# A change to a kernel

A Trainium2 kernel in raw Bass. Each change is traced through the code before it is run; then its result is given, and at the end why.

## The inputs

From the reference program:

~~~python
kernel_name = 'mk_flamingo_gated_d1_seqx_r8_191c3a'
~~~

The reference program's inputs, by name, type and shape:

~~~text
x: float32 [64, 128, 128]
ctx_1024: float32 [64, 77, 128]
g_xattn: float32 [1]
g_ffn: float32 [1]
L0_xattn_wq: float32 [128, 128]
L0_xattn_wk: float32 [128, 128]
L0_xattn_wv: float32 [128, 128]
L0_ffn_Wr: float32 [128, 8]
L0_ffn_br: float32 [8]
L0_ffn_W1: float32 [8, 128, 256]
L0_ffn_b1: float32 [8, 256]
L0_ffn_W2: float32 [8, 256, 128]
L0_ffn_b2: float32 [8, 128]
~~~

## The kernel

This version passes the check below. Parts that the changes do not touch are left out, as marked.

~~~python
from contextlib import ExitStack
import concourse.bass as bass
from concourse import mybir
ALU = mybir.AluOpType
ACT = mybir.ActivationFunctionType
AXIS_X = mybir.AxisListType.X
F32 = mybir.dt.float32
BF16 = mybir.dt.bfloat16
U32 = mybir.dt.uint32
I32 = mybir.dt.int32
EPS = 1e-5
CHUNKS = (8, 12, 12, 12, 12)
DENSE = 8
MAX_LAG = 8
SCORE_LAG = 13
OUT_LAG = 14
ROUTER_LAG = 20
def upper(ap):
    return ap.bitcast(BF16).rearrange("p (n t) -> p n t", t=2)[:, :, 1]
def clip(n, top):
    return max(0, min(n, top))
def flamingo_kernel(nc, x, ctx_t, g_xattn, g_ffn, w_att_t, w_router, b_router, w1, b1, w2, b2, out):
    B, S, D = x.shape
    NG, _, KEYS4 = ctx_t.shape
    NB = B // NG
    KEYS = KEYS4 // NB
    HEADS, DEPTH = 16, D // 16
    PER = 4
    HG = HEADS // PER
    ROWS = 128 // PER
    E = w_router.shape[1]
    HID = w1.shape[1] // E
    HC = HID // 128
    VW = DEPTH + 1
    WIDE = NB * S
    SCALE = 1.0 / float(DEPTH) ** 0.5
    assert S == 128 and D == 128 and NB == 4 and E == 8
    NC = len(CHUNKS)
    SEQ0 = [sum(CHUNKS[:c]) for c in range(NC)]
    QUADS = [(2 * n + 8) // 4 for n in CHUNKS]
    TILES = [4 * q for q in QUADS]
    QUAD0 = [sum(QUADS[:c]) for c in range(NC)]
    NQ = sum(QUADS)
    NMAX, TMAX = max(CHUNKS), max(TILES)
    SB, G0 = sum(CHUNKS), sum(CHUNKS) // NB
    assert SB + DENSE == B and all(n % NB == 0 for n in CHUNKS) and DENSE == 2 * NB
    CHUNK_OF = [c for c, n in enumerate(CHUNKS + (DENSE,)) for _ in range(n)]
    SEQ0.append(SB)
    CHUNK_OF_QUAD = [c for c in range(NC) for _ in range(QUADS[c])]
    LAST_ATT = B + OUT_LAG
    ROUTED = [SEQ0[c] + CHUNKS[c] - NB + ROUTER_LAG for c in range(NC)]
    RANKED = [t + 2 for t in ROUTED]
    PLACED = [t + 5 for t in ROUTED]
    SCATTER_AT, QUAD_AT, ADD_AT = [], [], []
    t = 0
    while len(ADD_AT) < SB:
        late = t >= LAST_ATT
        for _ in range(3 if late else 2):
            last = QUAD0[CHUNK_OF[len(ADD_AT)]] + QUADS[CHUNK_OF[len(ADD_AT)]] - 1 if len(ADD_AT) < SB else NQ
            if len(SCATTER_AT) < SB and PLACED[CHUNK_OF[len(SCATTER_AT)]] < t:
                SCATTER_AT.append(t)
            elif len(QUAD_AT) > last and QUAD_AT[last] + 3 <= t:
                ADD_AT.append(t)
        if len(QUAD_AT) < NQ and t not in RANKED:
            c = CHUNK_OF_QUAD[len(QUAD_AT)]
            whole = SEQ0[c] + CHUNKS[c]
            if len(SCATTER_AT) >= whole and SCATTER_AT[whole - 1] + (2 if late else 4) <= t:
                QUAD_AT.append(t)
        t += 1
    GATHERED = [ADD_AT[b // NB * NB + NB - 1] for b in range(SB)]
    SUM_AT = [GATHERED[b] + (2 if GATHERED[b] >= LAST_ATT else 4 + b % NB // 2) for b in range(SB)]
    assert SUM_AT == sorted(SUM_AT)
    GATED_ALL = B - NB + ROUTER_LAG
    DENSE_AT = []
    t = GATED_ALL + 1
    while len(DENSE_AT) < DENSE // NB * E:
        DENSE_AT.append(t)
        t += 2 if t < QUAD_AT[-1] else 1
    STORE_AT = [SUM_AT[NB * g + NB - 1] + 2 for g in range(G0)] + [DENSE_AT[E - 1] + 2, DENSE_AT[2 * E - 1] + 2]
    SLOTS = max(STORE_AT) + 1
    with ExitStack() as stack:
        def sb(name, shape, dt=F32):
            return stack.enter_context(nc.sbuf_tensor(name, shape, dt))
        def sem(name):
            return stack.enter_context(nc.semaphore(name))
# ... lines 86 to 90 left out
        w1_lo = sb("w1_lo", [128, E * HID], BF16)
        w2_sb = sb("w2_sb", [128, E * HC * D])
        wr_sb = sb("wr_sb", [128, E])
        br_sb = sb("br_sb", [128, E])
        b1_cols = sb("b1_cols", [128, E * HC])
        b2_split = sb("b2_split", [96, E * HID], BF16)
        ones_b = sb("ones_b", [96, 128], BF16)
# ... lines 98 to 106 left out
        upto_one = sb("upto_one", [128, E, E])
        tile_rows = sb("tile_rows", [128, NMAX])
        tile_no = sb("tile_no", [128, TMAX])
        xs_all = sb("xs_all", [128, B, D])
# ... lines 111 to 127 left out
        o_rden = sb("o_rden", [128, HEADS])
        o_norm = sb("o_norm", [128, HEADS, DEPTH])
        stats2 = sb("stats2", [128, 6])
        mv2 = [sb(f"mv2_{i}", [128, NB, 2]) for i in range(2)]
        ve2 = [sb(f"ve2_{i}", [128, NB]) for i in range(2)]
        rstd2 = [sb(f"rstd2_{i}", [128, NB]) for i in range(2)]
        xn2 = sb("xn2", [128, NB, D])
        xT2 = sb("xT2", [128, WIDE])
        rows = [sb(f"rows{i}", [128, NMAX, 2 * D], BF16) for i in range(2)]
        logits = sb("logits", [128, NMAX, E])
        best = [sb(f"best{k}", [128, NMAX]) for k in range(2)]
        is_best = [sb(f"is_best{k}", [128, NMAX, E]) for k in range(2)]
        ranked = [sb(f"ranked{k}", [128, NMAX, E]) for k in range(2)]
        rank_no = [sb(f"rank_no{k}", [128, NMAX]) for k in range(2)]
        chosen = [sb(f"chosen{k}", [128, NMAX, E]) for k in range(2)]
        masked = sb("masked", [128, NMAX, E])
        both = sb("both", [128, NMAX + 1, E], BF16)
        gap = sb("gap", [128, NMAX])
        gap_exp = sb("gap_exp", [128, NMAX])
        gap_one = sb("gap_one", [128, NMAX])
        gap_inv = sb("gap_inv", [128, NMAX])
        gate = [[sb(f"gate{k}_{i}", [128, NMAX]) for i in range(4)] for k in range(2)]
        gate_all = sb("gate_all", [128, DENSE, E])
        more_rows = sb("more_rows", [128, E, NMAX])
        n_tiles = sb("n_tiles", [128, E])
        tile_end_parts = sb("tile_end_parts", [128, E, E])
        tile_end = sb("tile_end", [128, E])
        row0 = sb("row0", [128, E])
        place = sb("place", [128, NMAX, E])
        placed = [sb(f"placed{k}", [128, NMAX, E]) for k in range(2)]
        at_f = [sb(f"at_f{k}", [128, NMAX]) for k in range(2)]
        at = [[sb(f"at{k}_{i}", [128, NMAX], U32) for i in range(4)] for k in range(2)]
        past = sb("past", [128, TMAX, E])
        past_sum = sb("past_sum", [128, TMAX])
        tile_w = [sb(f"tile_w{i}", [128, TMAX], I32) for i in range(2)]
        tile_b = [sb(f"tile_b{i}", [128, TMAX], I32) for i in range(2)]
        xsT = [sb(f"xsT{i}", [128, 2, 512], BF16) for i in range(3)]
        hidden = sb("hidden", [128, 4, 2, HC, 128])
        ys = [sb(f"ys{i}", [128, 4, D]) for i in range(2)]
        back = [sb(f"back{k}", [128, 16, D]) for k in range(2)]
        dense_rows = q_hl
        dense_hidden = [q_st[i][:].rearrange("p h n -> p (h n)").bitcast(F32).rearrange("p (m n) -> p m n", m=HC)
                        for i in range(2)]
        q_dram = [nc.dram_tensor(f"q_dram{i}", [128, 4, WIDE], BF16).ap() for i in range(2)]
        k_dram = [nc.dram_tensor(f"k_dram{i}", [ROWS, 4, HG, KEYS4], BF16).ap() for i in range(2)]
        nm_dram = [nc.dram_tensor(f"nm_dram{i}", [128 // 2, S], BF16).ap() for i in range(2)]
        xs_dram = [nc.dram_tensor(f"xs_dram{i}", [TMAX * 128, 2 * D], BF16).ap() for i in range(2)]
        ys_dram = [nc.dram_tensor(f"ys_dram{i}", [TMAX * 128, D], F32).ap() for i in range(2)]
        flat = "p a b -> p (a b)"
        b2_rows, b2_rest = (back[k][:].rearrange(flat)[0:96, 0:E * D] for k in range(2))
        def bank(name):
            return stack.enter_context(nc.psum_tensor(name, [128, 512], F32))
# ... lines 180 to 187 left out
        def per(name, n):
            return [sem(f"{name}{i}") for i in range(n)]
        s_wa, s_gin, s_w = sem("attention_weights_loaded"), sem("gates_loaded"), sem("expert_weights_loaded")
        s_bias = sem("biases_loaded")
# ... lines 192 to 195 left out
        s_gall = sem("gates_of_all_experts_step")
        p_dhid, p_dy = sem("pe_dense_hidden"), sem("pe_dense_y")
        s_x = per("x_loaded", NG)
        s_ctx = per("ctx_loaded", 2)
# ... lines 200 to 202 left out
        s_clear = per("rows_of_tiles_cleared", 2)
        s_scat = per("rows_scattered", NC)
        s_xs = per("tiles_loaded", 3)
        s_yst = per("outputs_stored", 2)
# ... lines 207 to 218 left out
        s_rt, s_gexp, s_place = sem("routing_step"), sem("gap_exp_made"), sem("places_of_experts_made")
        s_relu, s_ys, s_half, s_sum = sem("hidden_made"), sem("ys_made"), sem("first_output_added"), sem("second_output_added")
        p_k, p_xT1, p_q, p_v, p_nm = (sem("pe_" + n) for n in ("k", "xT1", "q", "v", "max_turned"))
        p_max, p_st, p_pv, p_oT = (sem("pe_" + n) for n in ("max_scores", "scores", "values", "o_turned"))
        p_xT2, p_rt, p_rank, p_hid, p_y = (sem("pe_" + n) for n in ("xT2", "router", "ranks", "hidden", "y"))
        CHOSEN, BOTH, GATED, ROUTE = 12, 14, 18, 33
        FILLS = 12
        SIZES = CHUNKS + (DENSE,)
        def active(s):
            return 0 <= s < B
        def group_on(g):
            return 0 <= g < NG
        def place_of(b):
            c = CHUNK_OF[b]
            return c, b - SEQ0[c]
        def quads_at(s):
            return [q for q in range(NQ) if QUAD_AT[q] == s]
        def quads_before(s):
            return len([q for q in range(NQ) if QUAD_AT[q] < s])
        def ranks_before(s):
            return len([c for c in range(NC) if RANKED[c] < s])
        def max_to(b, h):
            return (max_bank, score_bank[0], score_bank[1], y_bank)[h] if b < NB else max_bank
        def dense_before(s):
            return len([n for n in range(len(DENSE_AT)) if DENSE_AT[n] < s])
        def two_banks(q):
            return QUAD_AT[q] >= GATED_ALL
        def dense_at(s):
            return [n for n in range(len(DENSE_AT)) if DENSE_AT[n] == s]
        def slots(slot):
            for t in range(SLOTS):
                slot(t)
        block = stack.enter_context(nc.Block())
        @block.sync
        def _(sp):
            x_g = x.rearrange("(g i) s d -> g s i d", i=NB)
            out_g = out.rearrange("(g i) s d -> g s i d", i=NB)
            def load_x(g):
                sp.dma_start(xs_all[:, NB * g:NB * (g + 1), :], x_g[g]).then_inc(s_x[g], 16)
            def load_ctx(g):
                if g >= 2:
                    sp.wait_ge(p_v, g - 1)
                sp.dma_start(ctx_in[g % 2][:], ctx_t[g]).then_inc(s_ctx[g % 2], 16)
            def store_k(g):
                sp.wait_ge(s_klo, g + 1)
                if g >= 2:
                    sp.wait_ge(s_kst[(g - 2) % 3], 16 * PER * ((g - 2) // 3 + 1))
                for t, half in ((0, 0), (2, 0), (1, 1)):
                    sp.dma_start(k_dram[g % 2][:, t, :, :].rearrange("p h n -> h p n"), k_hl[g % 2][:, half, :]
                                 ).then_inc(s_kw[g % 2], 16)
# ... lines 269 to 282 left out
            def store_q(g):
                sp.wait_ge(s_qlo, g + 1)
                if g >= 2:
                    sp.wait_ge(s_qst[(g - 2) % 3], 16 * ((g - 2) // 3 + 1))
                sp.dma_start(q_dram[g % 2][:, 0:2, :], q_hl[g % 2][:, 0:1, :].to_broadcast(
                    [128, 2, WIDE])).then_inc(s_qw[g % 2], 16)
                sp.dma_start(q_dram[g % 2][:, 2, :], q_hl[g % 2][:, 1, :]).then_inc(s_qw[g % 2], 16)
            def stack_q(g):
                sp.wait_ge(s_qw[g % 2], 32 * (g // 2 + 1))
                if g >= 3:
                    sp.wait_ge(p_st, HG * NB * (g - 2))
                sp.dma_start(q_st[g % 3][:], q_dram[g % 2].rearrange("(h p) t n -> (p t) h n", h=HG)
                             ).then_inc(s_qst[g % 3], 16)
            def store_max(g, half):
                sp.wait_ge(s_nmT, 2 * g + half + 1)
                sp.dma_start(nm_dram[half], nmT[:]).then_inc(s_nw[half], 16)
            def stack_max(g, half):
                sp.wait_ge(s_nw[half], 16 * (g + 1))
                sp.dma_start(q_st[g % 3][3::16, :, half * 2 * S:(half + 1) * 2 * S],
                             nm_dram[half].rearrange("(a h i) q -> a h (i q)", a=2 * PER, h=HG)).then_inc(s_nst[half][g % 3], 16)
            def load_tiles(q):
                c = CHUNK_OF_QUAD[q]
                sp.wait_ge(s_scat[c], 32 * CHUNKS[c])
                if q >= 3:
                    sp.wait_ge(p_hid, 2 * (q - 2))
                first = 512 * (q - QUAD0[c])
                for h in range(2):
                    sp.dma_start(xsT[q % 3][:, h, :], xs_dram[c % 2][first:first + 512, h * D:(h + 1) * D],
                                 transpose=True).then_inc(s_xs[q % 3], 16)
            def store_out(g):
                if g < G0:
                    sp.wait_ge(s_sum, NB * (g + 1))
                else:
                    sp.wait_ge(s_dsum, NB * E * (g - G0 + 1))
                sp.dma_start(out_g[g], xs_all[:, NB * g:NB * (g + 1), :]).then_inc(s_out, 16)
# ... lines 318 to 352 left out
        def _(pe):
            mm = nc.tensor.matmul
            def seq_cut(b, width):
                return slice((b % NB) * width, (b % NB + 1) * width)
            def project_k(g):
                pe.wait_ge(s_ctx[g % 2], 16 * (g // 2 + 1))
                if g >= 4:
                    pe.wait_ge(s_xT2, clip(g - 3, NG))
                elif g >= 1:
                    pe.wait_ge(s_v, g)
                mm(group_bank[:, 0:KEYS4], wk_sb, ctx_in[g % 2][:], start=True, stop=True).then_inc(p_k, 1)
            def turn_x1(g):
                pe.wait_ge(s_klo, g + 1)
                pe.wait_ge(s_xn1, NB * (g + 1))
                for i in range(NB):
                    last = nc.tensor.transpose(group_bank[:, i * S:(i + 1) * S], xn1[:, i, :], ident[:])
                last.then_inc(p_xT1, 1)
            def project_q(g):
                pe.wait_ge(s_xT1, g + 1)
                mm(group_bank[:], wq_sb, xT1[:], start=True, stop=True).then_inc(p_q, 1)
            def project_v(g):
                pe.wait_ge(s_qlo, g + 1)
                for i in range(NB):
                    last = mm(group_bank[0:KEYS, i * D:(i + 1) * D], ctx_in[g % 2][:, i * KEYS:(i + 1) * KEYS], wv_sb,
                              start=True, stop=True, skip_group_check=True)
                last.then_inc(p_v, 1)
            def turn_x2(g):
                pe.wait_ge(s_v, clip(g + 4, NG))
                if g + 4 > NG:
                    pe.wait_ge(s_xT2, g)
                pe.wait_ge(s_xn2, NB * (g + 1))
                for i in range(NB):
                    last = nc.tensor.transpose(group_bank[:, i * S:(i + 1) * S], xn2[:, i, :], ident[:])
                last.then_inc(p_xT2, 1)
# ... lines 387 to 399 left out
            def turn_max(g, half):
                pe.wait_ge(s_nm, 2 * (2 * g + half + 1))
                b = NB * (g + 2) + 2 * half + 1 - OUT_LAG
                if active(b):
                    pe.wait_ge(s_onorm, b + 1)
                nc.tensor.transpose(o_bank[:].bitcast(BF16)[0:64, 0:S], nm_hl[:].rearrange("p j t c -> p (j t c)"),
                                    ident_b[:]).then_inc(p_nm, 1)
            def scores(b, h):
                g = b // NB
                if b % NB == 0 and h == 0:
                    pe.wait_ge(s_nst[0][g % 3], 16 * (g // 3 + 1))
                if b % NB == 2 and h == 0:
                    pe.wait_ge(s_nst[1][g % 3], 16 * (g // 3 + 1))
                if HG * b + h >= 2:
                    pe.wait_ge(s_exp, HG * b + h - 1)
                for j in range(PER):
                    last = mm(score_bank[h % 2][0:KEYS, j * S:(j + 1) * S], k_st[g % 3][:, h, b % NB, j, :],
                              q_st[g % 3][:, h, seq_cut(b, S)], start=True, stop=True, skip_group_check=True)
                last.then_inc(p_st, 1)
# ... lines 419 to 431 left out
            def turn_o(b, t):
                pe.wait_ge(s_oT, b + 1)
                if t % NB == 0 and group_on(t // NB - 3):
                    pe.wait_ge(s_nmT, 2 * (t // NB - 2))
                if t % NB == 2 and group_on(t // NB - 2):
                    pe.wait_ge(s_nmT, 2 * (t // NB - 2) + 1)
                if b:
                    pe.wait_ge(s_onorm, b)
                for h in range(HG):
                    last = nc.tensor.transpose(o_bank[:, h * S:(h + 1) * S], oT[:, h * S:(h + 1) * S], ident[:])
                last.then_inc(p_oT, 1)
            def route(g, t):
                if g == 0:
                    pe.wait_ge(s_bias, 16 * 3)
                pe.wait_ge(s_max, clip(HG * (t - MAX_LAG) + 2, HG * B))
                if g:
                    pe.wait_ge(s_logit, g)
                pe.wait_ge(s_xT2, g + 1)
                for i in range(NB):
                    last = mm(max_bank[:, router_out][:, i * E:(i + 1) * E], xT2[:, i * S:(i + 1) * S], wr_sb[:],
                              start=True, stop=True, skip_group_check=True)
                last.then_inc(p_rt, 1)
            def ranks(c):
                n = CHUNKS[c]
                pe.wait_ge(s_rt, ROUTE * c + BOTH)
                if quads_before(RANKED[c]):
                    pe.wait_ge(s_ys, quads_before(RANKED[c]))
                o = y_bank[:, 0:(n + 1) * E]
                mm(o, before_b[:], both[:, 0:n + 1, :].rearrange("p n e -> p (n e)"), start=True, stop=False,
                   skip_group_check=True)
                for k in range(n):
                    last = mm(o[:, (k + 1) * E:], ones_sq[:], both[:, k:k + 1, :].to_broadcast([128, n - k, E]),
                              start=False, stop=(k == n - 1), skip_group_check=True)
                last.then_inc(p_rank, 1)
            held = {}
            def name_weights(q):
                c = CHUNK_OF_QUAD[q]
                at_tile = 4 * (q - QUAD0[c])
                if at_tile == 0:
                    pe.wait_ge(s_rt, ROUTE * (c + 1))
                _, held[q] = nc.values_load_multi_w_load_instructions(
                    tile_w[c % 2][0:1, at_tile:at_tile + 4], engines=[mybir.EngineType.PE], min_val=0,
                    max_val=(E - 1) * HID, skip_runtime_bounds_check_because="DVE clamps the expert's number to 0..7")
            def hidden_part(q, half):
# ... lines 476 to 490 left out
                for t in range(2 * half, 2 * half + 2):
                    w = held[q][t]
                    cut = slice(t * 128, (t + 1) * 128)
                    for m in range(HC):
# ... lines 495 to 498 left out
                        last = mm(o, w_hi[:, at_w], tiles[:, 1, cut], start=False, stop=True, skip_group_check=True)
                last.then_inc(p_hid, 1)
            def rows_out(q):
                pe.wait_ge(s_relu, 2 * q + 2)
# ... lines 503 to 515 left out
            def dense_units(n):
# ... lines 517 to 521 left out
                if n:
                    pe.wait_ge(s_drelu, HC * n)
                w_hi = upper(w1_sb[:])
                for m in range(HC):
# ... lines 526 to 530 left out
                    mm(score_bank[m][:], w_hi[:, cut], dense_rows[g % 2][:, 1, :], start=False, stop=True,
                       skip_group_check=True).then_inc(p_dhid, 1)
            def dense_out(n):
                e = n % E
                to = (oT_bank, o_bank)[n % 2]
                pe.wait_ge(s_drelu, HC * (n + 1))
                if n == 0:
                    pe.wait_ge(s_oT, B)
# ... lines 539 to 543 left out
                for i in range(NB):
                    o = to[:, i * D:(i + 1) * D]
                    mm(o, ones_b[:], b2_split[:, e * HID:e * HID + D], start=True, stop=False, skip_group_check=True)
                    for m in range(HC):
                        last = mm(o, dense_hidden[n % 2][:, m, i * S:(i + 1) * S],
                                  w2_sb[:, (e * HC + m) * D:(e * HC + m + 1) * D], start=False, stop=(m == HC - 1),
                                  skip_group_check=True)
                last.then_inc(p_dy, 1)
            def slot(t):
                u, r = t // NB, t % NB
# ... lines 554 to 613 left out
        def _(act):
            copy = nc.scalar.copy
            def clear_k(i):
                copy(k_st[i][:].rearrange("p h i j k -> p (h i) (j k)"), zeros_b[:, None, 0:KEYS4].to_broadcast(
                    [128, HG * NB, KEYS4])).then_inc(s_kzero, 1)
            def turned_max(g, half):
                k = 2 * g + half
                act.wait_ge(p_nm, k + 1)
                if k:
                    act.wait_ge(s_nw[(k - 1) % 2], 16 * ((k - 1) // 2 + 1))
                copy(nmT[:], o_bank[:].bitcast(BF16)[0:64, 0:S]).then_inc(s_nmT, 1)
            def output_rows(b):
                act.wait_ge(p_pv, HG * (b + 1))
                if b:
                    act.wait_ge(p_oT, b)
                copy(oT[:], oT_bank[:]).then_inc(s_oT, 1)
            def exp_scores(b, h):
                act.wait_ge(p_st, HG * b + h + 1)
                if b:
                    act.wait_ge(p_pv, HG * (b - 1) + h + 1)
                nc.scalar.activation(probs[h][:], score_bank[h % 2][0:KEYS, :], ACT.Exp, scale=SCALE).then_inc(s_exp, 1)
            def k_high(g):
                act.wait_ge(p_k, g + 1)
                if g >= 2:
                    act.wait_ge(s_kw[g % 2], 48 * (g // 2))
                copy(k_hl[g % 2][:, 0, :], group_bank[:, 0:KEYS4]).then_inc(s_khi, 1)
            def q_high(g):
                act.wait_ge(p_q, g + 1)
                if g >= 2:
                    act.wait_ge(s_qw[g % 2], 32 * (g // 2))
                copy(q_hl[g % 2][:, 0, :], group_bank[:]).then_inc(s_qhi, 1)
            def turned_x1(g):
                act.wait_ge(p_xT1, g + 1)
                if g:
                    act.wait_ge(p_q, g)
                copy(xT1[:], group_bank[:]).then_inc(s_xT1, 1)
            def v_columns(g):
                act.wait_ge(p_v, g + 1)
                if g == 0:
                    act.wait_ge(s_fill, FILLS)
                if g >= 3:
                    act.wait_ge(p_pv, HG * NB * (g - 2))
                copy(v_cols[g % 3][:, :, :, 0:DEPTH], group_bank[0:KEYS, :].rearrange(
                    "p (i h d) -> p i h d", i=NB, h=HEADS)).then_inc(s_v, 1)
            def turned_x2(g):
                act.wait_ge(p_xT2, g + 1)
                if g:
                    act.wait_ge(p_rt, g)
                copy(xT2[:], group_bank[:]).then_inc(s_xT2, 1)
            def rows_high(g):
                c, i = place_of(NB * g)
                act.wait_ge(s_xn2, NB * (g + 1))
                if i == 0 and c < 2:
                    act.wait_ge(s_b2s, 5)
                if i == 0 and c >= 2:
                    act.wait_ge(s_scat[c - 2], 32 * CHUNKS[c - 2])
                copy(rows[c % 2][:, i:i + NB, 0:D], xn2[:]).then_inc(s_rhi, 1)
            held = {}
            def name_biases(q):
                c = CHUNK_OF_QUAD[q]
                at_tile = 4 * (q - QUAD0[c])
                if at_tile == 0:
                    act.wait_ge(s_rt, ROUTE * (c + 1))
                if q == 0:
                    act.wait_ge(s_b1c, 16)
                _, held[q] = nc.values_load_multi_w_load_instructions(
                    tile_b[c % 2][0:1, at_tile:at_tile + 4], engines=[mybir.EngineType.Activation], min_val=0,
                    max_val=(E - 1) * HC, skip_runtime_bounds_check_because="DVE clamps the expert's number to 0..7")
            def relu(q, half):
                k = 2 * q + half
                act.wait_ge(p_hid, k + 1)
                if q >= 2:
                    act.wait_ge(p_y, q - 1)
# ... lines 687 to 694 left out
            def outputs(q):
                act.wait_ge(p_y, q + 1)
                if q >= 2:
                    act.wait_ge(s_yst[q % 2], 16 * (q // 2))
                copy(ys[q % 2][:].rearrange("p t d -> p (t d)"), y_bank[:]).then_inc(s_ys, 1)
            def store_y(q):
                c = CHUNK_OF_QUAD[q]
                act.wait_ge(s_ys, q + 1)
                if q == QUAD0[c] and c >= 2:
                    for g in range(SEQ0[c - 2] // NB, SEQ0[c - 1] // NB):
                        act.wait_ge(s_back[g], 16 * 2 * NB)
                first = 512 * (q - QUAD0[c])
                act.dma_start(ys_dram[c % 2][first:first + 512, :].rearrange(
                    "(t p) w -> p t w", p=128), ys[q % 2][:]).then_inc(s_yst[q % 2], 16)
            def gap_exponent(c):
                n = SIZES[c]
                act.wait_ge(s_rt, ROUTE * c + CHOSEN)
                nc.scalar.activation(gap_exp[:, 0:n], gap[:, 0:n], ACT.Exp).then_inc(s_gexp, 1)
            def b2_part(k):
                halves = b2_split[:].rearrange("p (e t d) -> p e t d", e=E, t=2)[:, :, 0, :]
                r = slice(32 * k, 32 * k + 1)
                part = (upper(b2_rows[r, :]), upper(b2_rest[r, :]), b2_rows[r, :])[k]
                act.wait_ge(s_fill, FILLS)
                act.wait_ge(s_b2s, 2)
                copy(halves[r], part.rearrange("p (e d) -> p e d", e=E)).then_inc(s_b2s, 1)
            def dense_rows_high(g):
                act.wait_ge(s_xT2, g + 1)
                act.wait_ge(s_qw[g % 2], 32 * (NG // 2))
                copy(dense_rows[g % 2][:, 0, :], xT2[:]).then_inc(s_dhi, 1)
            def dense_relu(n):
                for m in range(HC):
                    j = (n % E) * HC + m
                    act.wait_ge(p_dhid, HC * n + m + 1)
                    if n >= 2:
                        act.wait_ge(p_dy, n - 1)
                    if n == 0 and m == 0:
                        act.wait_ge(s_b1c, 16)
                    nc.scalar.activation(dense_hidden[n % 2][:, m, :], score_bank[m][:], ACT.Relu,
                                         bias=b1_cols[:, j:j + 1]).then_inc(s_drelu, 1)
# ... lines 734 to 819 left out
        def _(dve):
            V = nc.vector
            def stats1_of(b):
                dve.wait_ge(s_x[b // NB], 16)
                if b:
                    dve.wait_ge(s_mv1, b)
                V.bn_stats(stats1[:], xs_all[:, b, :]).then_inc(s_bn1, 1)
            def mean_var1(b):
                g, i = b // NB, b % NB
                dve.wait_ge(s_bn1, b + 1)
                if i == 0 and g >= 2:
                    dve.wait_ge(s_xn1, NB * (g - 1))
                V.bn_aggr(mv1[g % 2][:, i, :], stats1[:]).then_inc(s_mv1, 1)
            def var_eps1(g):
                dve.wait_ge(s_mv1, NB * (g + 1))
                if g >= 2:
                    dve.wait_ge(s_rstd1, g - 1)
                V.tensor_scalar_add(ve1[g % 2][:], mv1[g % 2][:, :, 1], EPS).then_inc(s_ve1, 1)
            def normed1(g):
                dve.wait_ge(s_rstd1, g + 1)
                if g:
                    dve.wait_ge(p_xT1, g)
                for i in range(NB):
                    V.tensor_scalar(xn1[:, i, :], xs_all[:, NB * g + i, :], mv1[g % 2][:, i, 0:1],
                                    rstd1[g % 2][:, i:i + 1], ALU.subtract, ALU.mult).then_inc(s_xn1, 1)
            def stats2_of(b):
                dve.wait_ge(s_x1, b + 1)
                if b:
                    dve.wait_ge(s_mv2, b)
                V.bn_stats(stats2[:], xs_all[:, b, :]).then_inc(s_bn2, 1)
            def mean_var2(b):
                g, i = b // NB, b % NB
                dve.wait_ge(s_bn2, b + 1)
                if i == 0 and g >= 2:
                    dve.wait_ge(s_xn2, NB * (g - 1))
                V.bn_aggr(mv2[g % 2][:, i, :], stats2[:]).then_inc(s_mv2, 1)
            def var_eps2(g):
                dve.wait_ge(s_mv2, NB * (g + 1))
                if g >= 2:
                    dve.wait_ge(s_rstd2, g - 1)
                V.tensor_scalar_add(ve2[g % 2][:], mv2[g % 2][:, :, 1], EPS).then_inc(s_ve2, 1)
            def normed2(g):
                dve.wait_ge(s_rstd2, g + 1)
                if g:
                    dve.wait_ge(p_xT2, g)
                    dve.wait_ge(s_rlo, clip(g, G0))
                for i in range(NB):
                    V.tensor_scalar(xn2[:, i, :], xs_all[:, NB * g + i, :], mv2[g % 2][:, i, 0:1],
                                    rstd2[g % 2][:, i:i + 1], ALU.subtract, ALU.mult).then_inc(s_xn2, 1)
            def rows_low(g):
                c, i = place_of(NB * g)
                dve.wait_ge(s_rhi, g + 1)
                V.tensor_tensor(rows[c % 2][:, i:i + NB, D:2 * D], xn2[:], rows[c % 2][:, i:i + NB, 0:D],
                                ALU.subtract).then_inc(s_rlo, 1)
            def k_low(g):
                dve.wait_ge(s_khi, g + 1)
                V.tensor_tensor(k_hl[g % 2][:, 1, :], group_bank[:, 0:KEYS4], k_hl[g % 2][:, 0, :],
                                ALU.subtract).then_inc(s_klo, 1)
            def q_low(g):
                dve.wait_ge(s_qhi, g + 1)
                V.tensor_tensor(q_hl[g % 2][:, 1, :], group_bank[:], q_hl[g % 2][:, 0, :],
                                ALU.subtract).then_inc(s_qlo, 1)
            def head_max(b, h):
                g, i = b // NB, b % NB
                dve.wait_ge(p_max, HG * b + h + 1)
                if i % 2 == 0 and h == 0 and g:
                    dve.wait_ge(s_nm, 2 * (2 * g - 1 + i // 2))
                V.tensor_reduce(neg_max[:, i // 2, :, h, i % 2], max_to(b, h)[:, 0:PER * KEYS].rearrange(
                    "p (j k) -> p j k", j=PER), AXIS_X, ALU.max, negate=True).then_inc(s_max, 1)
            def max_halves(g, half):
                maxes = neg_max[:, half].rearrange("p j h i -> p (j h i)")
                hi = upper(maxes).rearrange("p (j c) -> p j c", j=PER)
                dve.wait_ge(s_max, HG * (NB * g + 2 * half + 2))
                if 2 * g + half:
                    dve.wait_ge(p_nm, 2 * g + half)
                V.tensor_copy(nm_hl[:, :, 0, :], hi).then_inc(s_nm, 1)
                V.tensor_tensor(nm_hl[:, :, 1, :], maxes.rearrange("p (j c) -> p j c", j=PER), hi,
                                ALU.subtract).then_inc(s_nm, 1)
            def heads_normed(b):
                heads = o_bank[:].rearrange("p (h v) -> p h v", h=HEADS)
                dve.wait_ge(p_oT, b + 1)
                if b:
                    dve.wait_ge(s_onorm, b)
                V.reciprocal(o_rden[:], heads[:, :, DEPTH]).then_inc(s_rden, 1)
                dve.wait_ge(s_rden, b + 1)
                if b:
                    dve.wait_ge(s_x1, b)
                V.tensor_tensor(o_norm[:], heads[:, :, 0:DEPTH], o_rden[:].unsqueeze(2).to_broadcast(
                    [128, HEADS, DEPTH]), ALU.mult).then_inc(s_onorm, 1)
            def add_attention(b):
                if b == 0:
                    dve.wait_ge(s_tanh, 1)
                dve.wait_ge(s_xn1, NB * (b // NB + 1))
                dve.wait_ge(s_onorm, b + 1)
                V.scalar_tensor_tensor(out=xs_all[:, b, :], in0=o_norm[:].rearrange("p h d -> p (h d)"),
                                       scalar=tanh_g[:, 0:1], in1=xs_all[:, b, :], op0=ALU.mult,
                                       op1=ALU.add).then_inc(s_x1, 1)
            def make_logits(g):
                c, i = place_of(NB * g)
                dve.wait_ge(p_rt, g + 1)
                if i == 0 and c:
                    dve.wait_ge(s_rt, ROUTE * (c - 1) + 6)
                V.tensor_tensor(logits[:, i:i + NB, :], max_bank[:, router_out].rearrange("p (i e) -> p i e", i=NB),
                                br_sb[:, None, :].to_broadcast([128, NB, E]), ALU.add).then_inc(s_logit, 1)
            def choose(c, k):
                n, r = SIZES[c], ROUTE * c + 6 * k
                cube = [128, n, E]
                values = (logits if k == 0 else masked)[:, 0:n, :]
                if k == 0:
                    dve.wait_ge(s_logit, (SEQ0[c] + n) // NB)
                    dve.wait_ge(s_fill, FILLS)
                if r:
                    dve.wait_ge(s_rt, r)
                V.tensor_reduce(best[k][:, 0:n], values, AXIS_X, ALU.max).then_inc(s_rt, 1)
                dve.wait_ge(s_rt, r + 1)
                V.tensor_tensor(is_best[k][:, 0:n, :], values, best[k][:, 0:n].unsqueeze(2).to_broadcast(cube),
                                ALU.is_equal).then_inc(s_rt, 1)
                dve.wait_ge(s_rt, r + 2)
                V.tensor_tensor(ranked[k][:, 0:n, :], is_best[k][:, 0:n, :],
                                countdown[:, None, :].to_broadcast(cube), ALU.mult).then_inc(s_rt, 1)
                dve.wait_ge(s_rt, r + 3)
                V.tensor_reduce(rank_no[k][:, 0:n], ranked[k][:, 0:n, :], AXIS_X, ALU.max).then_inc(s_rt, 1)
                dve.wait_ge(s_rt, r + 4)
                V.tensor_tensor(chosen[k][:, 0:n, :], ranked[k][:, 0:n, :],
                                rank_no[k][:, 0:n].unsqueeze(2).to_broadcast(cube), ALU.is_equal).then_inc(s_rt, 1)
                dve.wait_ge(s_rt, r + 5)
                if k == 0:
                    V.scalar_tensor_tensor(out=masked[:, 0:n, :], in0=chosen[0][:, 0:n, :], scalar=-3.0e38,
                                           in1=values, op0=ALU.mult, op1=ALU.add).then_inc(s_rt, 1)
                else:
                    V.tensor_tensor(gap[:, 0:n], best[1][:, 0:n], best[0][:, 0:n], ALU.subtract).then_inc(s_rt, 1)
            def choose_both(c):
                n, r = CHUNKS[c], ROUTE * c + CHOSEN
                if c:
                    dve.wait_ge(p_rank, c)
                V.memset(both[:, n, :], 0.0).then_inc(s_rt, 1)
                dve.wait_ge(s_rt, r + 1)
                V.tensor_tensor(both[:, 0:n, :], chosen[0][:, 0:n, :], chosen[1][:, 0:n, :], ALU.add).then_inc(s_rt, 1)
            def make_gates(c):
                n, r = SIZES[c], ROUTE * c + (BOTH if c < NC else CHOSEN)
                first, second = gate[0][c % 4][:, 0:n], gate[1][c % 4][:, 0:n]
                dve.wait_ge(s_gexp, c + 1)
                V.tensor_scalar_add(gap_one[:, 0:n], gap_exp[:, 0:n], 1.0).then_inc(s_rt, 1)
                dve.wait_ge(s_rt, r + 1)
                V.reciprocal(gap_inv[:, 0:n], gap_one[:, 0:n]).then_inc(s_rt, 1)
                dve.wait_ge(s_rt, r + 2)
                if c >= 4:
                    dve.wait_ge(s_sum, SEQ0[c - 3])
                V.tensor_scalar(first, gap_inv[:, 0:n], tanh_g[:, 1:2], None, ALU.mult).then_inc(s_rt, 1)
                dve.wait_ge(s_rt, r + 3)
                V.tensor_tensor(second, first, gap_exp[:, 0:n], ALU.mult).then_inc(s_rt, 1)
            def gates_of_all():
                first, second = (gate[k][NC % 4][:, 0:DENSE].unsqueeze(2).to_broadcast([128, DENSE, E]) for k in range(2))
                dve.wait_ge(s_rt, ROUTE * NC + CHOSEN + 4)
                V.tensor_tensor(placed[0][:, 0:DENSE, :], chosen[0][:, 0:DENSE, :], first, ALU.mult).then_inc(s_gall, 1)
                V.tensor_tensor(placed[1][:, 0:DENSE, :], chosen[1][:, 0:DENSE, :], second, ALU.mult).then_inc(s_gall, 1)
                dve.wait_ge(s_gall, 2)
                V.tensor_tensor(gate_all[:], placed[0][:, 0:DENSE, :], placed[1][:, 0:DENSE, :], ALU.add).then_inc(s_gall, 1)
            def dense_rows_low(g):
                dve.wait_ge(s_dhi, g - G0 + 1)
                V.tensor_tensor(dense_rows[g % 2][:, 1, :], xT2[:], dense_rows[g % 2][:, 0, :],
                                ALU.subtract).then_inc(s_dlo, 1)
            def dense_add(n):
                g, e = G0 + n // E, n % E
                y = (oT_bank, o_bank)[n % 2]
                dve.wait_ge(p_dy, n + 1)
                if n == 0:
                    dve.wait_ge(s_gall, 3)
                if e == 0:
                    dve.wait_ge(s_xn2, NB * (g + 1))
                else:
                    dve.wait_ge(s_dsum, NB * n)
                for i in range(NB):
                    to = xs_all[:, NB * g + i, :]
                    V.scalar_tensor_tensor(out=to, in0=y[:, i * D:(i + 1) * D],
                                           scalar=gate_all[:, NB * g + i - SB, e:e + 1], in1=to, op0=ALU.mult,
                                           op1=ALU.add).then_inc(s_dsum, 1)
            def count_tiles(c):
                n, r = CHUNKS[c], ROUTE * c + GATED
                ranks = y_bank[:, 0:(n + 1) * E].rearrange("p (n e) -> p n e", e=E)
                dve.wait_ge(p_rank, c + 1)
                dve.wait_ge(s_rt, r)
                V.tensor_tensor(more_rows[:, :, 0:n], ranks[:, n, :].unsqueeze(2).to_broadcast([128, E, n]),
                                tile_rows[:, None, 0:n].to_broadcast([128, E, n]), ALU.is_gt).then_inc(s_rt, 1)
                dve.wait_ge(s_rt, r + 1)
                V.tensor_reduce(n_tiles[:], more_rows[:, :, 0:n], AXIS_X, ALU.add).then_inc(s_rt, 1)
                dve.wait_ge(s_rt, r + 2)
                V.tensor_tensor(tile_end_parts[:], upto[:], n_tiles[:, None, :].to_broadcast([128, E, E]),
                                ALU.mult).then_inc(s_rt, 1)
                dve.wait_ge(s_rt, r + 3)
# ... lines 1010 to 1012 left out
                dve.wait_ge(s_rt, r + 5)
                V.scalar_tensor_tensor(out=place[:, 0:n, :], in0=row0[:, None, :].to_broadcast([128, n, E]),
                                       scalar=128.0, in1=ranks[:, 0:n, :], op0=ALU.mult,
                                       op1=ALU.add).then_inc(s_place, 1)
            def find_places(c, k):
                n, r = CHUNKS[c], ROUTE * c + GATED + 5 + 3 * k
                if k == 0:
                    dve.wait_ge(s_place, c + 1)
                V.tensor_tensor(placed[k][:, 0:n, :], chosen[k][:, 0:n, :], place[:, 0:n, :], ALU.mult).then_inc(s_rt, 1)
                dve.wait_ge(s_rt, r + 1)
                V.tensor_reduce(at_f[k][:, 0:n], placed[k][:, 0:n, :], AXIS_X, ALU.add).then_inc(s_rt, 1)
                dve.wait_ge(s_rt, r + 2)
                if c >= 4:
                    for g in range(SEQ0[c - 4] // NB, SEQ0[c - 3] // NB):
                        dve.wait_ge(s_back[g], 16 * 2 * NB)
                V.tensor_copy(at[k][c % 4][:, 0:n], at_f[k][:, 0:n]).then_inc(s_rt, 1)
            def name_experts(c):
                T, r = TILES[c], ROUTE * c + GATED + 11
                V.tensor_tensor(past[:, 0:T, :], tile_no[:, 0:T].unsqueeze(2).to_broadcast([128, T, E]),
                                tile_end[:, None, :].to_broadcast([128, T, E]), ALU.is_ge).then_inc(s_rt, 1)
                dve.wait_ge(s_rt, r + 1)
                V.tensor_reduce(past_sum[:, 0:T], past[:, 0:T, :], AXIS_X, ALU.add).then_inc(s_rt, 1)
                dve.wait_ge(s_rt, r + 2)
                if c >= 2:
                    dve.wait_ge(p_hid, 2 * QUAD0[c - 1])
                if c >= 2:
                    dve.wait_ge(s_relu, 2 * QUAD0[c - 1])
                V.tensor_scalar(tile_b[c % 2][:, 0:T], past_sum[:, 0:T], E - 1.0, float(HC), ALU.min,
                                ALU.mult).then_inc(s_rt, 1)
                V.tensor_scalar(tile_w[c % 2][:, 0:T], past_sum[:, 0:T], E - 1.0, float(HID), ALU.min,
                                ALU.mult).then_inc(s_rt, 1)
            def add_experts(b):
                g = b // NB
                c, i = place_of(b)
                to = xs_all[:, b, :]
                dve.wait_ge(s_back[g], 16 * 2 * NB)
                dve.wait_ge(s_rt, ROUTE * c + GATED)
                V.scalar_tensor_tensor(out=to, in0=back[0][:, b % 16, :], scalar=gate[0][c % 4][:, i:i + 1], in1=to,
                                       op0=ALU.mult, op1=ALU.add).then_inc(s_half, 1)
                dve.wait_ge(s_half, b + 1)
                V.scalar_tensor_tensor(out=to, in0=back[1][:, b % 16, :], scalar=gate[1][c % 4][:, i:i + 1], in1=to,
                                       op0=ALU.mult, op1=ALU.add).then_inc(s_sum, 1)
            def split_experts(part):
                half = slice(part * (E * HID // 2), (part + 1) * (E * HID // 2))
                dve.wait_ge(s_w, 16 * 8)
                V.tensor_tensor(w1_lo[:, half], w1_sb[:, half], upper(w1_sb[:])[:, half],
                                ALU.subtract).then_inc(s_wlo, 1)
            def routing_step(c, step):
                if step == 0:
                    choose(c, 0)
                if step == 1:
                    choose(c, 1)
                    choose_both(c)
                if step == 2:
                    make_gates(c)
                if step == 3:
                    count_tiles(c)
                if step == 4:
                    find_places(c, 0)
                    find_places(c, 1)
                if step == 5:
                    name_experts(c)
            def slot(t):
# ... lines 1076 to 1106 left out
                for b in range(SB):
                    if SUM_AT[b] == t:
                        add_experts(b)
                for n in dense_at(t - 1):
                    dense_add(n)
                if active(mx):
# ... lines 1113 to 1121 left out
                if t in (33, 34):
                    split_experts(t - 33)
                for c in range(NC):
                    if ROUTED[c] <= t <= PLACED[c]:
                        routing_step(c, t - ROUTED[c])
                if t == GATED_ALL:
                    choose(NC, 0)
                    choose(NC, 1)
                    make_gates(NC)
                    gates_of_all()
            V.memset(zeros_b[:], 0.0).then_inc(s_zeros, 1)
            V.memset(oT_bank[:], 0.0).then_inc(s_ozero, 1)
            slots(slot)
        @block.gpsimd
        def _(pool):
            G = nc.gpsimd
            def rstd1_of(g):
                pool.wait_ge(s_ve1, g + 1)
                if g >= 2:
                    pool.wait_ge(s_xn1, NB * (g - 1))
                G.tensor_tensor(rstd1[g % 2][:], ve1[g % 2][:], power[:], ALU.pow).then_inc(s_rstd1, 1)
            def rstd2_of(g):
                pool.wait_ge(s_ve2, g + 1)
                if g >= 2:
                    pool.wait_ge(s_xn2, NB * (g - 1))
                G.tensor_tensor(rstd2[g % 2][:], ve2[g % 2][:], power[:], ALU.pow).then_inc(s_rstd2, 1)
            def keep_pace(t, n, k):
                if t < LAST_ATT:
                    pool.wait_ge(p_st, clip(HG * (t - SCORE_LAG) + 2 * n + k, HG * B))
                elif k == 0:
                    if n == 0:
                        pool.wait_ge(p_hid, 2 * quads_before(t))
                    if n == 1:
                        pool.wait_ge(p_hid, 2 * quads_before(t) + len(quads_at(t)))
                    if n >= 2:
                        pool.wait_ge(p_y, quads_before(t))
                    if dense_before(t):
                        pool.wait_ge(p_dhid, HC * dense_before(t))
            def scatter(b, n):
                c, i = place_of(b)
                if i == 0:
                    if c < 2:
                        pool.wait_ge(s_clear[c], 16 * 8)
                    pool.wait_ge(s_rt, ROUTE * (c + 1))
                    pool.wait_ge(s_rlo, (SEQ0[c] + CHUNKS[c]) // NB)
                    if c >= 2:
                        for q in range(QUAD0[c - 1] - 3, QUAD0[c - 1]):
                            pool.wait_ge(s_xs[q % 3], 32 * (q // 3 + 1))
                for k in range(2):
                    keep_pace(SCATTER_AT[b], n, k)
                    G.indirect_dma_start(out=xs_dram[c % 2], out_offset=bass.IndirectOffsetOnAxis(
                        ap=at[k][c % 4][:, i:i + 1], axis=0), in_=rows[c % 2][:, i, :],
                        in_offset=None).then_inc(s_scat[c], 16)
            def gather(b, n):
                g = b // NB
                c, i = place_of(b)
                if i == 0:
                    last = QUAD0[c] + QUADS[c] - 1
                    for q in (last - 1, last):
                        pool.wait_ge(s_yst[q % 2], 16 * (q // 2 + 1))
                if b % NB == 0 and g >= 4:
                    pool.wait_ge(s_sum, NB * (g - 3))
                for k in range(2):
                    keep_pace(ADD_AT[b], n, k)
                    G.indirect_dma_start(out=back[k][:, b % 16, :], out_offset=None,
                                         in_=ys_dram[c % 2][0:TILES[c] * 128, :],
                                         in_offset=bass.IndirectOffsetOnAxis(ap=at[k][c % 4][:, i:i + 1], axis=0)
                                         ).then_inc(s_back[g], 16)
            def split_bias(of, rest, done):
                pool.wait_ge(s_bias, 16 * 3)
                G.tensor_tensor(rest, of, upper(of), ALU.subtract).then_inc(done, 1)
                pool.wait_ge(done, 1)
                G.tensor_tensor(of[64:96], rest[64:96], upper(rest[64:96]), ALU.subtract).then_inc(done, 1)
                pool.wait_ge(done, 2)
            def slot(t):
                u, r = t // NB, t % NB
# ... lines 1198 to 1215 left out
            G.memset(ident_b[:], 0.0).then_inc(s_ident0, 1)
            pool.wait_ge(s_ident0, 2)
            for t in (ident, ident_b):
                G.affine_select(out=t[:], in_=t[:], compare_op=ALU.not_equal, fill=1.0, base=0,
# ... lines 1220 to 1225 left out
            for t in v_cols:
                G.memset(t[:, :, :, DEPTH], 1.0).then_inc(s_fill, 1)
            pool.wait_ge(s_power, 1)
            pool.wait_ge(s_fill, 4)
            G.affine_select(out=before_b[:], in_=ones_sq[:], compare_op=ALU.is_gt, fill=0.0, base=0,
                            pattern=[[1, 128]], channel_multiplier=-1).then_inc(s_fill, 1)
# ... lines 1232 to 1240 left out
def kernel(x, ctx_1024, g_xattn, g_ffn, L0_xattn_wq, L0_xattn_wk, L0_xattn_wv, L0_ffn_Wr, L0_ffn_br,
# ... lines 1242 to 1247 left out
    B, K, D = ctx.shape
    E, _, H = np.asarray(L0_ffn_W1).shape
# ... lines 1250 to 1263 left out
    aps = [nc.dram_tensor(k, v.shape, mybir.dt.from_np(v.dtype), kind="ExternalInput").ap()
           for k, v in arrays.items()]
    out = nc.dram_tensor("out", x.shape, F32, kind="ExternalOutput").ap()
# ... lines 1267 to 1270 left out
~~~

## The check

Each version is built for the chip and then run in the instruction-level simulator with its race detector on. The run must end, and the outputs must be finite and agree with the reference within bounds. A version can fail by a data race, a semaphore race, a deadlock, NaN or inf, wrong values, a read of memory that it has not written, or a refusal by the build. The simulator fills memory that was never written with NaN and refuses most reads of bytes that still belong to an earlier tile. The race detector takes semaphore waits and drains, with what follows from them, as order. Queue order serves between TensorE's matmuls and transposes, except in the row-tile case below; on another engine it does not order a compute instruction's write after an earlier compute instruction's read, whatever the distance. It also counts as data races, when nothing orders them, two engines on one PSUM bank and 32-partition quadrant, reads included; two matmuls from different row tiles of one tiling mode into one bank and quadrant; and two Pool instructions in which different Q7 cores both read or both write the same 16 partitions, the cores being counted from each operand's start partition. A wait on an engine's compute instruction covers its earlier compute instructions. Most reads of SBUF or PSUM bytes last written under another tensor's name are refused, padding included.

## Change 1, to the kernel above

~~~diff
--- before.py
+++ after.py
@@ -9,7 +9,7 @@
 U32 = mybir.dt.uint32
 I32 = mybir.dt.int32
 EPS = 1e-5
-CHUNKS = (8, 12, 12, 12, 12)
+CHUNKS = (12, 12, 12, 12, 8)
 DENSE = 8
 MAX_LAG = 8
 SCORE_LAG = 13
@@ -55,7 +55,7 @@
     t = 0
     while len(ADD_AT) < SB:
         late = t >= LAST_ATT
-        for _ in range(3 if late else 2):
+        for _ in range(2):
             last = QUAD0[CHUNK_OF[len(ADD_AT)]] + QUADS[CHUNK_OF[len(ADD_AT)]] - 1 if len(ADD_AT) < SB else NQ
             if len(SCATTER_AT) < SB and PLACED[CHUNK_OF[len(SCATTER_AT)]] < t:
                 SCATTER_AT.append(t)
@@ -1148,15 +1148,21 @@
             def keep_pace(t, n, k):
                 if t < LAST_ATT:
                     pool.wait_ge(p_st, clip(HG * (t - SCORE_LAG) + 2 * n + k, HG * B))
-                elif k == 0:
+                    return
+                if quads_at(t):
                     if n == 0:
-                        pool.wait_ge(p_hid, 2 * quads_before(t))
-                    if n == 1:
-                        pool.wait_ge(p_hid, 2 * quads_before(t) + len(quads_at(t)))
-                    if n >= 2:
+                        pool.wait_ge(p_hid, 2 * quads_before(t) + k)
+                    elif k == 0:
                         pool.wait_ge(p_y, quads_before(t))
-                    if dense_before(t):
-                        pool.wait_ge(p_dhid, HC * dense_before(t))
+                    else:
+                        pool.wait_ge(p_hid, 2 * quads_before(t) + 2)
+                if dense_at(t):
+                    if n == 0:
+                        pool.wait_ge(p_dhid, HC * dense_before(t) + k)
+                    elif k == 0:
+                        pool.wait_ge(p_dhid, HC * dense_before(t) + HC)
+                    elif dense_at(t - 1):
+                        pool.wait_ge(p_dy, dense_before(t))
             def scatter(b, n):
                 c, i = place_of(b)
                 if i == 0:
~~~

### Trace

1. The diff, hunk by hunk.
   - `CHUNKS`: (8, 12, 12, 12, 12) becomes (12, 12, 12, 12, 8). This moves SEQ0, QUAD0, ROUTED, RANKED, PLACED, SCATTER_AT, QUAD_AT, ADD_AT and SUM_AT, plus waits computed from them (`s_sum`, `s_rt`, `s_back`, `p_hid`, `s_relu`, `s_scat` among them).
   - Schedule loop: `range(3 if late else 2)` becomes `range(2)`, touching SCATTER_AT, ADD_AT and, through them, QUAD_AT and SUM_AT.
   - `keep_pace`: new late waits on `p_hid`, `p_y`, `p_dhid`, `p_dy`, issued by Pool before indirect DMAs.

2. Constants. The assertion `SB + DENSE == B` gives B = 64, SB = 56, NG = 16, G0 = 14. SEQ0 = 0, 12, 24, 36, 48, 56. QUADS = 8, 8, 8, 8, 6, so NQ = 38 as before. QUAD0 = 0, 8, 16, 24, 32. NMAX = 12 and TMAX = 32 are unchanged, so no buffer shape grows. ROUTED = 28, 40, 52, 64, 72. RANKED = 30, 42, 54, 66, 74. PLACED = 33, 45, 57, 69, 77. LAST_ATT = 78, GATED_ALL = 80.

3. Schedule loop by hand, two events per slot, scatters first.
   - Scatters 0..11 at 34..39. Quads 0..7 need 39 + 4, so 43..50.
   - Scatters 12..23 at 46..51. Quads 8..15 at 55..62.
   - Adds need QUAD_AT[7] + 3 = 53. Adds 0..9 at 53..57.
   - Scatters 24..35 take priority at 58..63. Adds 10, 11 at 64.
   - Quads 16..23 need 63 + 4: 67..73, then 75, since 74 is in RANKED.
   - Chunk 1 adds need 62 + 3 = 65: adds 12..21 at 65..69.
   - Scatters 36..47 at 70..75. Adds 22, 23 at 76.
   - Slot 77 is empty. Scatters 48..55 at 78..81. Quads 24..31 at 78..85, quads 32..37 at 86..91. Adds 24..35 at 82..87, 36..47 at 88..93, 48..55 at 94..97.

4. SUM_AT. GATHERED takes the last add of each group of four.
   - Group 0: 54, sums 58, 58, 59, 59. Group 1: 56, sums 60, 60, 61, 61.
   - Group 2: 64, sums 68, 68, 69, 69. Group 3: 66, sums 70, 70, 71, 71.
   - Group 4: 68, sums 72, 72, 73, 73.
   - Group 5: 76. This is below 78, so the rule is `4 + b % NB // 2`: sums 80, 80, 81, 81.
   - Group 6: 83, sums 85. The list is sorted, and the assertion holds.

5. Do DVE's waits on tile names and places still point backward? `name_experts(2)` in slot 57 wants `p_hid` 16, quads 0..7, last at 50. `name_experts(3)` in slot 69 wants 32, quads to 15, last at 62. `name_experts(4)` in slot 77 wants 48, quads to 23, last at 75. `find_places(4, ...)` in slot 76 wants `s_back` of groups 0..2, gathered by 64. On slot numbers each producer comes earlier. Part of `slot` is left out, so exact offsets of PE and ACT are not claimed.

6. Does the gate buffer wait still point backward? `make_gates` has `if c >= 4: dve.wait_ge(s_sum, SEQ0[c - 3])`. For c = 4 it runs at ROUTED[4] + 2 = 74 and asks for SEQ0[1] = 12. Sequence 11 is summed in slot 69, so that one is met.

7. The other user is `make_gates(NC)`, c = 5, called under `if t == GATED_ALL`, slot 80. It asks for SEQ0[2] = 24. Who increments `s_sum`? Only the second `scalar_tensor_tensor(...).then_inc(s_sum, 1)` in `add_experts`, on DVE itself. The printed slot issues `add_experts(b)` where `SUM_AT[b] == t`. By the end of the adds of slot 80, b = 0..21 are issued, giving `s_sum` = 22. Sequences 22 and 23 are in slot 81, behind the wait in the same instruction stream. Could it be that the final DENSE routing comes after them? No: `slots` walks t upward, and `make_gates(NC)` is in slot 80. DVE waits for 24 with 22 the most it can ever supply.

8. Cross-check against the old constants, since the old wait had the same form. There SEQ0[2] = 20. ROUTED was 24, 36, 48, 60, 72, and PLACED 29, 41, 53, 65, 77. Scatters 0..7 ran at 30..33, quads 0..5 at 37, 39..43, and scatters 8..19 at 42..47. Quads 6..13 ran at 51..58, so adds 8..17 fell at 61..65. Scatters of chunk 3 took 66..71, and adds 18, 19 came at 72. Sequence 19 was summed at 77, before slot 80, so the old wait was met. The reordering moves the requirement from 20 to 24 sequences, and the last two are two slots' halves too late. The `range` edit plays no part here: the first late slot is 78, after ADD_AT[23] = 76.

9. The new `keep_pace`. For t < 78 the `p_st` wait is unchanged. In slot 78, quad 24 is scheduled: n = 0 waits for `p_hid` 48 + k, and n = 1 with k = 0 waits for `p_y` 24, k = 1 for `p_hid` 50. These are monotone thresholds on PE counters and quads_before(78) = 24. Could the pacing starve quad 24's own source rows? Scatters of chunk 3 finished at 75, so quad 24 does not need the scatters of slot 78. DENSE_AT starts at 81 and reaches consecutive slots 91, 92, so `p_dy` waits begin from 92. `dense_add` for the first dense unit waits for `s_gall` 3, which follows `make_gates(NC)`, so the dense tail cannot proceed either. Parts of `hidden_part`, `dense_units` and `dense_out` are left out; nothing is claimed from them.

10. Does anything fail sooner? The `rows` reuse in `rows_high` still waits for `s_scat[c - 2]` at `32 * CHUNKS[c - 2]`, 384 for c = 2, 3, 4, matching 12 sequences times two DMAs. Gathers for g >= 4 wait for `s_sum` NB * (g - 3); g = 5 wants 8. The `at` buffer is guarded by `s_back`, and `ys_dram` reuse by `s_back` of chunk c - 2 in `store_y`. Loads of `xs_dram` keep their `s_scat` waits and scatters their `s_xs` waits. All but the gathers' `s_sum` wait, which goes by g, are parametric in the chunk lists and scale with them, and no new unordered access appears.

11. Weighing. The self-wait of step 7 is independent of timing: DVE's own order puts the last two needed increments behind the wait. No other printed place shows a race, an illegal operand or a fresh read. The forecast is that DVE stops in slot 80 on `s_sum` >= 24 with the count at 22, other engines drain into waits behind it, and the run ends in a deadlock.

Verdict before the run: it deadlocks (chance of passing: 3 in 100).

### Result

The version deadlocked.

~~~text
DeadlockException: Deadlock detected!
simulate(): machine quiescent with 10 timeline(s) still parked — deadlock:
  Core 0: DVE waits for an instruction of its own.
  Core 0: DVE is stuck at I-19005 (TensorScalarPtr, kernel.py:968): second_output_added (Sem224) is 22 and must be >= 24. DVE I-19017 (TensorScalarPtr, kernel.py:1053) would add 1, but comes 7 instructions after this wait, on the same engine; 33 more instructions would add to it.
  Core 0: SP is stuck at I-639 (DMACopy, kernel.py:317): second_output_added (Sem224) is 22 and must be >= 24. DVE I-19017 (TensorScalarPtr, kernel.py:1053) would add 1, but comes 7 instructions after I-19005, where DVE is stuck; 33 more instructions would add to it.
  Core 0: ACT is stuck at I-15553 (EventSemaphore, just before kernel.py:691): pe_hidden (Sem237) is 60 and must be >= 61. PE I-10427 (Matmult, kernel.py:499) would add 1, but comes 20 instructions after I-10371, where PE is stuck; 15 more instructions would add to it.
  Core 0: PL is stuck at I-20120 (RegisterMove, just before kernel.py:1192): pe_hidden (Sem237) is 60 and must be >= 61. PE I-10427 (Matmult, kernel.py:499) would add 1, but comes 20 instr
~~~

## Trying a fix

Step 7 found it: `make_gates(NC)` makes DVE wait in slot 80 for `s_sum` 24, count 22. The wait protects `gate` from overwriting. `GATHERED` of group 5 is 76, so moving its sums to 78 supplies both increments and needs no extra buffer.

~~~diff
--- before.py
+++ after.py
@@ -69,5 +69,5 @@
         t += 1
     GATHERED = [ADD_AT[b // NB * NB + NB - 1] for b in range(SB)]
-    SUM_AT = [GATHERED[b] + (2 if GATHERED[b] >= LAST_ATT else 4 + b % NB // 2) for b in range(SB)]
+    SUM_AT = [GATHERED[b] + (2 if GATHERED[b] >= LAST_ATT - 2 else 4 + b % NB // 2) for b in range(SB)]
     assert SUM_AT == sorted(SUM_AT)
     GATED_ALL = B - NB + ROUTER_LAG
~~~

Sequences 20 to 23 are all summed in slot 78, so `s_sum` reaches 24 before slot 80. Only group 5 moves; `SUM_AT` stays sorted and its store moves from 83 to 80. Their gathers come in slots 75 and 76, under the `p_st` pacing already passed. The late `p_hid`, `p_y`, `p_dhid` and `p_dy` waits were not all reached in the failed run; a cycle or race there, through left-out lines, is the main risk. Chance of passing: 82 in 100.

The patched version passed the check.

The run confirms a cure: `make_gates(NC)` keeps its wait and the late pacing of `keep_pace` passes too; it was not run on a chip. The forecast's "slots 75 and 76" is false: adds 20 and 21 fall in slot 69, 22 and 23 in 76. The patch gives up slots between gather and sum for group 5, four or five down to two. Calling `make_gates(NC)` a slot later is another place, untried.

## Why change 1 failed

The rule is in the code: an in-order engine must not wait for an increment that only its own later instruction supplies. The wait in `make_gates` guards the reuse of a `gate` buffer by `c % 4`, and for the dense call it reaches sums whose slots `SUM_AT` sets.

The wait stood in the passing kernel too. There sequence 19 was summed in slot 77, so the count of 20 was met before slot 80.

A chip would hang too: the Trainium skill's PSUM page calls VectorE's queue strict FIFO, and its hang page names unsatisfiable waits as a cause.

The trace in hindsight. The forecast of the trace was right, and step 7 decided it. Its two counts are the ones that the message prints.

One phrase in step 8 is false: "two slots' halves too late". Sequences 22 and 23 are summed in slot 81, one slot after 80. The recounted numbers of steps 2 to 7 that decide the case hold.

Steps 5 and 9 touch left-out lines of `slot`, `hidden_part`, `dense_units` and `dense_out`; the finding needs none of them. The failing run left the later `keep_pace` waits open. The patched version runs through them with the change's `CHUNKS` and `range(2)` in place, and passes.

To carry over. When chunk sizes or their order change in a kernel with a fixed slot schedule, recompute every buffer-reuse wait that an engine places on its own counter, the final extra chunk's included, and check that the needed increments are issued before that wait.
